# A change to a kernel

A Trainium2 kernel in Tile. Each change is traced through the code before it is run; then its result is given, and at the end why.

## The inputs

The reference program's inputs, by name, type and shape:

~~~text
x: float32 [16, 128, 256]
ctx_2048: float32 [16, 128, 256]
L0_attn_Wq: float32 [256, 2048]
L0_attn_bq: float32 [2048]
L0_attn_Wcmp: float32 [256, 1]
L0_attn_bcmp: float32 [1]
L0_attn_Wk: float32 [256, 128]
L0_attn_bk: float32 [128]
L0_attn_Wv: float32 [256, 128]
L0_attn_bv: float32 [128]
L0_attn_Wlk: float32 [256, 2048]
L0_attn_blk: float32 [2048]
L0_attn_Wlv: float32 [256, 2048]
L0_attn_blv: float32 [2048]
L0_attn_qn_w: float32 [128]
L0_attn_kn_w: float32 [128]
L0_attn_Wo: float32 [2048, 256]
L0_attn_bo: float32 [256]
L0_xattn_Wq: float32 [256, 256]
L0_xattn_bq: float32 [256]
L0_xattn_Wkv: float32 [256, 512]
L0_xattn_bkv: float32 [512]
L0_xattn_Wp: float32 [256, 256]
L0_xattn_bp: float32 [256]
L0_ffn_w_gate_up: float32 [2048, 256]
L0_ffn_w_down: float32 [256, 1024]
L1_attn_Wq: float32 [256, 256]
L1_attn_Wk: float32 [256, 256]
L1_attn_Wv: float32 [256, 256]
L1_attn_Wo: float32 [256, 256]
L1_xattn_context_lens: int32 [1]
L1_xattn_Wq: float32 [256, 256]
L1_xattn_bq: float32 [256]
L1_xattn_gq: float32 [256]
L1_xattn_Wk: float32 [256, 256]
L1_xattn_bk: float32 [256]
L1_xattn_gk: float32 [256]
L1_xattn_Wv: float32 [256, 256]
L1_xattn_bv: float32 [256]
L1_xattn_Wk_img: float32 [256, 256]
L1_xattn_bk_img: float32 [256]
L1_xattn_gk_img: float32 [256]
L1_xattn_Wv_img: float32 [256, 256]
L1_xattn_bv_img: float32 [256]
L1_xattn_Wo: float32 [256, 256]
L1_xattn_bo: float32 [256]
L1_ffn_gate_w: float32 [16, 256]
L1_ffn_w1: float32 [16, 352, 256]
L1_ffn_w2: float32 [16, 256, 176]
L1_ffn_shared_w1: float32 [704, 256]
L1_ffn_shared_w2: float32 [256, 352]
~~~

## The kernel

This version passes the check below. Parts that the changes do not touch are left out, as marked.

~~~python
import math
from contextlib import ExitStack
import numpy as np
import concourse.bass as bass
import concourse.tile as tile
from concourse import mybir
from concourse._compat import with_exitstack
from concourse.masks import make_identity
F32 = mybir.dt.float32
BF16 = mybir.dt.bfloat16
U8 = mybir.dt.uint8
U16 = mybir.dt.uint16
AF = mybir.ActivationFunctionType
ALU = mybir.AluOpType
AX = mybir.AxisListType
PSUM = bass.MemoryType.PSUM
P = 128
HID = 256
NB = 16
NT = NB * P
NG = 4
G = 512
NEG = -1e30
ROUND = 12582912.0
def bc(ap, axis, n):
    a = ap.unsqueeze(axis)
    shape = list(a.shape)
    shape[axis] = n
    return a.to_broadcast(shape)
@with_exitstack
def decoder(ctx: ExitStack, tc: tile.TileContext, w: dict, out: bass.AP):
    nc = tc.nc
    const = ctx.enter_context(tc.tile_pool(name="const", bufs=1))
    stat = ctx.enter_context(tc.tile_pool(name="stat", bufs=4))
# ... lines 35 to 37 left out
    xT = [const.tile([P, 2, G], F32, name=f"xT{g}") for g in range(NG)]
    xs = [const.tile([P, HID], F32, name=f"x{t}") for t in range(NB)]
    xT_dram = w["xT"].rearrange("(k p) n -> p k n", p=P)
    for g in range(NG):
        nc.sync.dma_start(out=xT[g], in_=xT_dram[:, :, g * G : (g + 1) * G])
    ctxT_dram = w["ctxT"].rearrange("(k p) n -> p k n", p=P)
    def xTt(t, k):
        return xT[t // 4][:, k, (t % 4) * P : (t % 4 + 1) * P]
    ident = const.tile([P, P], F32, name="ident")
    make_identity(nc, ident)
    ident16 = const.tile([P, P], BF16, name="ident16")
    nc.vector.tensor_copy(ident16, ident)
    causal = const.tile([P, P], F32, name="causal")
    nc.gpsimd.memset(causal, 0.0)
    nc.gpsimd.affine_select(
        out=causal, in_=causal, compare_op=ALU.is_ge, fill=NEG, base=0, pattern=[[-1, P]], channel_multiplier=1
# ... lines 54 to 56 left out
    eps6 = const.tile([P, 1], F32, name="eps6")
    nc.gpsimd.memset(eps6, 1e-6)
    def load_w(pool, name, engine=None):
        ap = w[name]
        k, n = ap.shape[0] // P, ap.shape[1]
        t = pool.tile([P, k, n], F32, name=f"w_{name}")
        (engine or nc.sync).dma_start(out=t, in_=ap.rearrange("(k p) n -> p k n", p=P))
        return t
    def load_row(pool, ap, name, tag=None, bufs=None):
        n = ap.shape[0]
        kw = {} if tag is None else {"tag": tag, "bufs": bufs}
        t = pool.tile([P, n], F32, name=name, **kw)
        nc.gpsimd.dma_start(out=t, in_=ap.partition_broadcast(P))
        return t
    def pad_heads(dst, src, j, i, d):
        nc.gpsimd.memset(dst, 0.0)
        nc.vector.tensor_copy(dst[:, :, :, 0:d], src.rearrange("p (j i d) -> p i j d", j=j, i=i))
    def rsqrt(dst, src, scale, eps):
        nc.scalar.activation(dst, src, AF.Ln, bias=eps, scale=scale)
        nc.scalar.activation(dst, dst, AF.Exp, scale=-0.5)
    def layernorm(g, psum, tag, last=False):
        mv = stat.tile([P, 4, 2], F32, tag="ln_mv", name="ln_mv")
        for i in range(4):
            st = stat.tile([P, 6], F32, tag="ln_st", name="ln_st")
            nc.vector.bn_stats(out=st, in_=xs[4 * g + i])
            nc.vector.bn_aggr(out=mv[:, i, :], in_=st)
        rstd = stat.tile([P, 4], F32, tag="ln_rstd", name="ln_rstd")
        rsqrt(rstd, mv[:, :, 1], 1.0, eps5)
        for i in range(4):
            t = 4 * g + i
            nc.vector.tensor_scalar(
                xs[t], xs[t], mv[:, i, 0:1], rstd[:, i : i + 1], ALU.subtract, ALU.mult
            )
            if last:
                nc.sync.dma_start(out=out[t * P : (t + 1) * P, :], in_=xs[t])
        if last:
            return
        for k in range(2):
            pt = psum.tile([P, 4, P], F32, tag=tag, name="ln_pt")
            for i in range(4):
                nc.tensor.transpose(pt[:, i, :], xs[4 * g + i][:, k * P : (k + 1) * P], ident)
            nc.scalar.copy(xT[g][:, k, :], pt.rearrange("p a b -> p (a b)"))
    def split3(a, parts):
        for n, part in enumerate(parts):
            nc.vector.tensor_copy(part, a)
            if n < 2:
# ... lines 103 to 116 stand in the diff
        bk_c = load_row(pool, w["L0_attn_bk"], "bk_c")
# ... lines 118 to 151 stand in the diff
                (a[:, 1, :], sin, gain[:, 0:32], scale),
                (b[:, 0, :], sin, gain[:, 32:64], -scale),
# ... lines 154 to 166 stand in the diff
            ta, tb = ta[:, :nh], tb[:, :nh]
            nc.vector.tensor_tensor(ta, bc(y[:, :, 0:32], 2, 2), bc(a, 1, nh), ALU.mult)
            nc.gpsimd.tensor_tensor(tb, bc(y[:, :, 32:64], 2, 2), bc(b, 1, nh), ALU.mult)
            nc.vector.tensor_tensor(
                dst[:, :, 0:64],
                ta.rearrange("p h a b -> p h (a b)"),
# ... lines 173 to 347 stand in the diff
        vq = pool.tile([P, NB, HID], BF16, name="vq")
        sv = pool.tile([P, 2], F32, name="sv")
        wq = load_w(pool, "L0_xattn_Wq")
        bq = load_row(pool, w["L0_xattn_bq"], "bq_x")
        wp = load_w(pool, "L0_xattn_Wp")
        bp = load_row(pool, w["L0_xattn_bp"], "bp")
        rows3 = [pool.tile([P, 16, 64], BF16, name=f"rows3_{i}") for i in range(2)]
        for t in rows3:
            nc.gpsimd.memset(t, 0.0)
        def quantised(wk, lhsT, weights, bias, scale, psum, tag):
            pq = psum.tile([P, 16, 16], F32, tag=tag, name="pq")
            for k in range(2):
                nc.tensor.matmul(
                    pq.rearrange("p h d -> p (h d)"), lhsT=lhsT(k), rhs=weights[:, k, :], start=k == 0, stop=k == 1
                )
            a = wk.tile([P, 16, 16], F32, tag="qa", name="qa", bufs=2)
            nc.vector.tensor_tensor(a, pq, bias.rearrange("p (h d) -> p h d", h=16), ALU.add)
            s = stat.tile([P, 16], F32, tag="qs", name="qs")
            nc.vector.tensor_reduce(s, a, AX.X, ALU.max, apply_absolute_value=True)
            nc.vector.tensor_scalar(s, s, scale / 127.0, 1e-8, ALU.mult, ALU.max)
            r = stat.tile([P, 16], F32, tag="qr", name="qr")
            nc.vector.reciprocal(r, s)
            if scale != 1.0:
                nc.vector.tensor_scalar_mul(r, r, scale)
            nc.gpsimd.tensor_tensor(a, a, bc(r, 2, 16), ALU.mult)
            return a, s
        def transposed3(rows, psum, tag):
            pt = psum.tile([P, 8, P], BF16, tag=tag, name="pt3")
            for i in range(8):
                nc.tensor.transpose(pt[:, i, :], rows[:, 2 * i : 2 * i + 2, :].rearrange("p h d -> p (h d)"), ident16)
            return pt
        with tc.tile_pool(name="l0x_1", bufs=1) as p1, tc.tile_pool(name="l0x_p0", bufs=2, space=PSUM) as ps0:
            ctxT = p1.tile([P, 2, NT], F32, name="ctxT")
            for g in range(NG):
                nc.sync.dma_start(out=ctxT[:, :, g * G : (g + 1) * G], in_=ctxT_dram[:, :, g * G : (g + 1) * G])
            wkv = load_w(p1, "L0_xattn_Wkv")
            bkv = load_row(p1, w["L0_xattn_bkv"], "bkv_x")
# ... lines 385 to 388 left out
            for c in range(2):
                for g in range(NG):
                    pv = ps0.tile([P, G], F32, tag="pv", name="pv")
                    for k in range(2):
                        nc.tensor.matmul(
                            pv,
                            lhsT=wkv[:, k, HID + c * P : HID + (c + 1) * P],
                            rhs=ctxT[:, k, g * G : (g + 1) * G],
# ... lines 397 to 399 left out
                    nc.scalar.activation(vT[:, c, g * G : (g + 1) * G], pv, AF.Identity, bias=bv[:, c : c + 1])
            nc.vector.tensor_reduce(sv, vT, AX.X, ALU.max, apply_absolute_value=True)
            nc.vector.tensor_scalar(sv, sv, 1.0 / 127.0, 1e-8, ALU.mult, ALU.max)
            rv = stat.tile([P, 2], F32, tag="rv", name="rv")
            nc.vector.reciprocal(rv, sv)
            for c in range(2):
                nc.vector.tensor_scalar(vT[:, c], vT[:, c], rv[:, c : c + 1], ROUND, ALU.mult, ALU.add)
                nc.vector.tensor_scalar(vqT[:, c], vT[:, c], ROUND, None, ALU.subtract)
            for t4 in range(NG):
                pt = ps0.tile([P, 4, 2, P], BF16, tag="pt3", name="ptv")
                for i in range(4):
                    for c in range(2):
                        at = t4 * G + (i // 2) * 2 * P
                        keys = vqT[:, c, at : at + 2 * P].rearrange("p (w j) -> p j w", j=2)
                        nc.tensor.transpose(pt[:, i, c, :], keys[:, i % 2, :], ident16)
                nc.scalar.copy(vq[:, 4 * t4 : 4 * t4 + 4, :].rearrange("p t (c d) -> p t c d", c=2), pt)
            for t in range(NB + 1):
                if t < NB:
# ... lines 418 to 423 left out
                if t > 0:
                    pt = transposed3(rows3[(t - 1) % 2], ps0, "pt3")
# ... lines 426 to 432 left out
        for h in range(16):
            at = slice(16 * (h % 8), 16 * (h % 8) + 16)
# ... lines 435 to 440 left out
        wk = ph.enter_context(tc.tile_pool(name="l0x_k", bufs=2))
        ps = ph.enter_context(tc.tile_pool(name="l0x_ps", bufs=1, space=PSUM))
        def queries(t):
# ... lines 444 to 448 left out
            qT = qz[t % 4]
            pt = transposed3(rows, ps, "misc")
# ... lines 451 to 460 left out
        def scores(gp, i, u, half, hh, st):
            qT, sq = groups[gp][0][u]
            s = ps.tile([P, 2, G], F32, tag="s", name="s", bufs=3)
            for c in range(2):
                at = (2 * half + c) * G
                nc.tensor.matmul(s[:, c, :], lhsT=qT[:, hh, i, :], rhs=kT[:, i, at : at + G], start=True, stop=True)
            nc.vector.tensor_scalar(
                st["e"][hh][:, half, :],
                s.rearrange("p a b -> p (a b)"),
                sq[:, 2 * i + hh : 2 * i + hh + 1],
                None,
                ALU.mult,
                ALU.max,
                accum_out=st["mx"][:, hh, half : half + 1],
            )
        def exponent(st):
            nm = stat.tile([P, 2], F32, tag="snm", name="snm")
            nc.vector.tensor_reduce(nm, st["mx"], AX.X, ALU.max, negate=True)
            st["nm"] = stat.tile([P, 2], F32, tag="snl", name="snl")
            nc.scalar.activation(st["nm"], nm, AF.Identity, bias=ln255)
        def weights8(gp, i, u, hh, st):
            a = wk.tile([P, 2 * G], U16, tag="a", name="a", bufs=4)
            nc.scalar.activation(
# ... lines 484 to 486 left out
                bias=st["nm"][:, hh : hh + 1],
                accum_out=groups[gp][1][:, u, 2 * i + hh : 2 * i + hh + 1],
            )
            at = wk.tile([P, 8, P], U16, tag="at", name="at", bufs=3)
# ... lines 491 to 528 left out
        steps = [(gp, i, u) for gp in range(NB // 2) for i in range(8) for u in range(2)]
        states, aTs, os = {}, {}, {}
        turns = {(7, 0): (0, 3), (7, 1): (3, 6), (8, 0): (6, 8), (8, 1): (8, 11), (9, 0): (11, 13), (9, 1): (13, 16)}
        with tc.manual_schedule(engines={mybir.EngineType.PE}):
# ... lines 533 to 538 left out
                        "mx": stat.tile([P, 2, 2], F32, tag="smx", name="smx"),
# ... lines 540 to 574 left out
        wk = ph.enter_context(tc.tile_pool(name="l0f_k", bufs=2))
        ps = ph.enter_context(tc.tile_pool(name="l0f_ps", bufs=2, space=PSUM))
# ... lines 577 to 595 left out
                py = ps.tile([P, HID], F32, tag="py", name="py")
# ... lines 597 to 605 left out
        sc = psum.tile([P, 4, P], F32, tag="sc", name="sc", bufs=3)
# ... lines 607 to 612 left out
        nm = stat.tile([P, 4], F32, tag="nm", name="nm")
        nc.vector.tensor_reduce(nm, sc, AX.X, ALU.max, negate=True)
# ... lines 615 to 619 left out
        pt = psum.tile([P, 4, P], F32, tag="tp", name="tp", bufs=2)
# ... lines 621 to 634 left out
        pt = psum.tile([P, 2, P], F32, tag="tp", name="tp_o", bufs=2)
# ... lines 636 to 639 left out
        py = psum.tile([P, HID], F32, tag="tp", name="py", bufs=2)
# ... lines 641 to 656 left out
            rs = stat.tile([P, nh], F32, tag="rs", name="rs")
# ... lines 658 to 670 left out
    with ExitStack() as ph:
        pool = ph.enter_context(tc.tile_pool(name="l1a", bufs=1))
        wk = ph.enter_context(tc.tile_pool(name="l1a_k", bufs=2))
        ps = ph.enter_context(tc.tile_pool(name="l1a_ps", bufs=2, space=PSUM))
# ... lines 675 to 677 left out
        for dst, nm in ((wqP, "L1_attn_WqT"), (wkP, "L1_attn_WkT")):
# ... lines 679 to 682 left out
        wo = load_w(pool, "L1_attn_WoT")
        group = {}
        def inputs_a(t):
# ... lines 686 to 691 left out
                        pp = ps.tile([P, G], F32, tag="proj", name="proj")
# ... lines 693 to 704 left out
            pp = ps.tile([P, HID], F32, tag="proj", name="proj_v")
# ... lines 706 to 714 left out
    with ExitStack() as ph:
        pool = ph.enter_context(tc.tile_pool(name="l1x", bufs=1))
        wk = ph.enter_context(tc.tile_pool(name="l1x_k", bufs=2))
        ps = ph.enter_context(tc.tile_pool(name="l1x_ps", bufs=2, space=PSUM))
        padded = {}
        for nm in ("Wq", "Wk_img"):
            src = load_w(pool, f"L1_xattn_{nm}")
            padded[nm] = pool.tile([P, 2, 4, 4, 32], F32, name=f"P_{nm}")
            for k in range(2):
                pad_heads(padded[nm][:, k], src[:, k], 4, 4, 16)
        for nm in ("bq", "bk_img", "gq", "gk_img"):
            src = load_row(pool, w[f"L1_xattn_{nm}"], f"r_{nm}")
            padded[nm] = pool.tile([P, 4, 4, 32], F32, name=f"P_{nm}")
# ... lines 728 to 730 left out
        wo = load_w(pool, "L1_xattn_Wo")
        bv = load_row(pool, w["L1_xattn_bv_img"], "bv_img")
        bo = load_row(pool, w["L1_xattn_bo"], "bo1")
        for t in range(NB):
            nc.gpsimd.tensor_tensor(xs[t], xs[t], bo, ALU.add)
        def normed(lhsT, weights, bias, gain, tag):
            pp = ps.tile([P, G], F32, tag="proj", name="proj")
            for k in range(2):
                nc.tensor.matmul(
                    pp, lhsT=lhsT(k), rhs=weights[:, k].rearrange("p i j d -> p (i j d)"), start=k == 0, stop=k == 1
                )
            a = wk.tile([P, G], F32, tag="na", name="na")
            nc.vector.tensor_tensor(a, pp, bias.rearrange("p i j d -> p (i j d)"), ALU.add)
            sq = wk.tile([P, G], F32, tag="nsq", name="nsq")
            ss = stat.tile([P, 1], F32, tag="nss", name="nss")
            nc.scalar.activation(sq, a, AF.Square, accum_out=ss)
            rs = stat.tile([P, 1], F32, tag="nrs", name="nrs")
            rsqrt(rs, ss, 1.0 / HID, eps6)
            nc.vector.scalar_tensor_tensor(a, a, rs, gain.rearrange("p i j d -> p (i j d)"), ALU.mult, ALU.mult)
            pt = ps.tile([P, 4, P], F32, tag="proj", name="pt_n")
            for i in range(4):
                nc.tensor.transpose(pt[:, i, :], a[:, i * P : (i + 1) * P], ident)
            aT = wk.tile([P, 4, P], F32, tag=tag, name=tag)
            nc.scalar.copy(aT, pt)
            return aT
        def inputs_x(t):
# ... lines 757 to 760 left out
            qT = normed(lambda k: xTt(t, k), padded["Wq"], padded["bq"], padded["gq"], "qT")
            kT = normed(ctx_t, padded["Wk_img"], padded["bk_img"], padded["gk_img"], "kT")
            pp = ps.tile([P, HID], F32, tag="proj", name="proj_v")
# ... lines 764 to 772 left out
    with ExitStack() as ph:
        pool = ph.enter_context(tc.tile_pool(name="l1f", bufs=1))
        wk = ph.enter_context(tc.tile_pool(name="l1f_k", bufs=2))
        ps = ph.enter_context(tc.tile_pool(name="l1f_ps", bufs=2, space=PSUM))
        NE, IE, IS = 16, 176, 352
# ... lines 778 to 783 left out
        wd = load_w(pool, "L1_ffn_w2T")
        wsd = pool.tile([P, 3, HID], F32, name="wsd")
# ... lines 786 to 789 left out
        for part in range(3):
            o = own[32 * part : 32 * part + 32]
            for base, step, cm in ((0, 1, -IE), (IE - 1, -1, IE)):
                nc.gpsimd.affine_select(
                    out=o, in_=o, compare_op=ALU.is_ge, fill=0.0, base=base, pattern=[[step, NR]], channel_multiplier=cm
# ... lines 795 to 799 left out
        for t in range(NB):
            pl = ps.tile([P, NE], F32, tag="gate", name="pl")
            for k in range(2):
                nc.tensor.matmul(pl, lhsT=xTt(t, k), rhs=wr[:, k, :], start=k == 0, stop=k == 1)
            nm = stat.tile([P, 1], F32, tag="rnm", name="rnm")
            nc.vector.tensor_reduce(nm, pl, AX.X, ALU.max, negate=True)
            pr = wk.tile([P, NE + 2], F32, tag="pr", name="pr")
            nc.vector.memset(pr[:, NE:], -1.0)
            s = stat.tile([P, 1], F32, tag="rsum", name="rsum")
            nc.scalar.activation(pr[:, 0:NE], pl, AF.Exp, bias=nm, accum_out=s)
            nc.vector.reciprocal(s, s)
            nc.vector.tensor_scalar(pr[:, 0:NE], pr[:, 0:NE], s, None, ALU.mult)
            t8 = stat.tile([P, 8], F32, tag="rt8", name="rt8")
            nc.vector.max(out=t8, in_=pr)
            nc.vector.memset(t8[:, 6:8], -1.0)
            rep = wk.tile([P, NE + 2], F32, tag="rrep", name="rrep")
            nc.vector.match_replace(out=rep, in_to_replace=t8, in_values=pr, imm_value=-2.0)
            cmb = wk.tile([P, NE], F32, tag="cmb", name="cmb")
            nc.vector.scalar_tensor_tensor(cmb, rep[:, 0:NE], -1.5, pr[:, 0:NE], ALU.is_lt, ALU.mult)
            split3(cmb, [cmb3[t % 2][:, part, 0:NE] for part in range(3)])
            pt = ps.tile([96, P], BF16, tag="up", name="pt_r")
            nc.tensor.transpose(pt, cmb3[t % 2].rearrange("p a b -> p (a b)"), ident16)
            nc.vector.tensor_copy(share[:, t * P : (t + 1) * P], pt)
        def gated(g, rows, gate, up, spread=None):
            pgu = []
            for wt, tag in ((gate, "gate"), (up, "up")):
                pp = ps.tile([P, G], F32, tag=tag, name=tag)
                for k in range(2):
                    nc.tensor.matmul(pp[:rows], lhsT=wt[:, k, :], rhs=xT[g][:, k, :], start=k == 0, stop=k == 1)
                pgu.append(pp)
            h = wk.tile([P, G], F32, tag="h", name="h", bufs=NI + 3 + 3)
            nc.scalar.activation(h[:rows], pgu[0][:rows], AF.Silu)
            nc.vector.tensor_tensor(h[:rows], h[:rows], pgu[1][:rows], ALU.mult)
            if spread is not None:
                psh = ps.tile([P, G], F32, tag="share", name="psh")
                nc.tensor.matmul(psh, lhsT=spread, rhs=share[:, g * G : (g + 1) * G], start=True, stop=True)
                nc.vector.tensor_tensor(h, h, psh, ALU.mult)
            return h
        for g in range(NG):
            parts = []
            for i in range(3):
                at, rows = i * P, min(P, IS - i * P)
                h = gated(g, rows, wsh[:, :, at : at + rows], wsh[:, :, IS + at : IS + at + rows])
                parts.append((h, wsd[:rows, i, :], rows))
            for i in range(NI):
                at = slice(i * P, (i + 1) * P)
                parts.append((gated(g, P, wg[:, :, at], wu[:, :, at], own[:, at]), wd[:, i, :], P))
            for i4 in range(4):
                t = 4 * g + i4
                py = ps.tile([P, HID], F32, tag="py", name="py")
                for n, (h, wt, rows) in enumerate(parts):
                    nc.tensor.matmul(
                        py, lhsT=h[:rows, i4 * P : (i4 + 1) * P], rhs=wt, start=n == 0, stop=n == len(parts) - 1
                    )
                nc.vector.tensor_tensor(xs[t], xs[t], py, ALU.add)
# ... lines 855 to 861 stand in the diff
]
def _rope_tables():
    inv = np.float32(1.0) / np.float32(10000.0) ** (np.arange(32, dtype=np.float32) * np.float32(2.0 / 64))
    tok = np.arange(P, dtype=np.float32)[:, None] * inv[None, :]
    end = (4 * (np.arange(P) % 32) + 3).astype(np.float32)[:, None] * inv[None, :]
    return np.stack([np.cos(tok), np.sin(tok), np.cos(end), np.sin(end)], axis=1).astype(np.float32)
def kernel(**inputs):
    import concourse.bacc as bacc
    from concourse.bass_utils import run_bass_kernel_spmd
    a = {k: np.asarray(v) for k, v in inputs.items()}
    x = a["x"].reshape(NT, HID)
    arrays = {n: a[n] for n in _NAMES}
    arrays["x"] = x
# ... lines 875 to 880 stand in the diff
    for n in ("Wq", "Wk", "Wv", "Wo"):
        arrays[f"L1_attn_{n}T"] = a[f"L1_attn_{n}"].T
    w1 = a["L1_ffn_w1"]
    half = w1.shape[1] // 2
    arrays["L1_ffn_w1g"] = w1[:, :half].reshape(-1, HID).T
    arrays["L1_ffn_w1u"] = w1[:, half:].reshape(-1, HID).T
    arrays["L1_ffn_w2T"] = a["L1_ffn_w2"].transpose(0, 2, 1).reshape(-1, HID)
    arrays["L1_ffn_gate_wT"] = a["L1_ffn_gate_w"].T
    arrays["L1_ffn_shared_w1T"] = a["L1_ffn_shared_w1"].T
    arrays["L1_ffn_shared_w2T"] = a["L1_ffn_shared_w2"].T
    nc = bacc.Bacc("TRN2", target_bir_lowering=False, num_devices=1)
    feed, aps = {}, {}
    for n, v in arrays.items():
        v = np.ascontiguousarray(v)
        feed[f"in_{n}"] = v
        aps[n] = nc.dram_tensor(f"in_{n}", v.shape, mybir.dt.from_np(v.dtype), kind="ExternalInput").ap()
    out = nc.dram_tensor("out", (NT, HID), F32, kind="ExternalOutput").ap()
    with tile.TileContext(nc) as tc:
        decoder(tc, aps, out)
    r = run_bass_kernel_spmd(nc, [feed], core_ids=[0])
    return r.results[0]["out"].reshape(NB, P, HID)
~~~

## The check

Each version is built for the chip and then run in the instruction-level simulator with its race detector on. The run must end, and the outputs must be finite and agree with the reference within bounds. A version can fail by a data race, a semaphore race, a deadlock, NaN or inf, wrong values, a read of memory that it has not written, or a refusal by the build. The simulator fills memory that was never written with NaN and refuses most reads of bytes that still belong to an earlier tile. Tile gives a tile its slot at its first write; tiles of one tag take their slots in the order in which the code first writes them, while other ready work may be reordered; a deadlock over slots is found when the kernel is built.

## Change 1, to the kernel above

~~~diff
--- before.py
+++ after.py
@@ -103,14 +103,13 @@
                 nc.vector.tensor_tensor(a, a, part, ALU.subtract)
     NH, D = 16, 128
     NC4 = P // 4
+    NK = NC4 + P
     with ExitStack() as ph:
         pool = ph.enter_context(tc.tile_pool(name="l0a", bufs=1))
-        wp = ph.enter_context(tc.tile_pool(name="l0a_w", bufs=2))
         wk = ph.enter_context(tc.tile_pool(name="l0a_k", bufs=2))
+        ps = ph.enter_context(tc.tile_pool(name="l0a_ps", bufs=2, space=PSUM))
         wcmp = pool.tile([P, 2, 1], F32, name="wcmp")
         nc.sync.dma_start(out=wcmp, in_=w["L0_attn_Wcmp"].rearrange("(k p) n -> p k n", p=P))
-        wk_c = load_w(pool, "L0_attn_Wk")
-        wv_c = load_w(pool, "L0_attn_Wv")
         rope_t = pool.tile([P, 4, 32], F32, name="rope_t")
         nc.sync.dma_start(out=rope_t, in_=w["rope"])
         bcmp = load_row(pool, w["L0_attn_bcmp"], "bcmp")
@@ -118,34 +117,44 @@
         bv_c = load_row(pool, w["L0_attn_bv"], "bv_c")
         qn = load_row(pool, w["L0_attn_qn_w"], "qn")
         kn = load_row(pool, w["L0_attn_kn_w"], "kn")
-        bo = load_row(pool, w["L0_attn_bo"], "bo0")
-        def head_weights(hg):
+        wts, bias = {}, {}
+        for hg in range(4):
             cols = slice(hg * G, (hg + 1) * G)
-            got = {}
-            for nm in ("Wq", "Wlk", "Wlv"):
-                t = wp.tile([P, 2, G], F32, tag=nm, name=f"{nm}_{hg}")
+            for nm in ("Wlk", "Wq", "Wlv"):
+                t = wts[nm, hg] = pool.tile([P, 2, G], F32, name=f"{nm}_{hg}")
                 nc.sync.dma_start(
                     out=t, in_=w[f"L0_attn_{nm}"].rearrange("(k p) n -> p k n", p=P)[:, :, cols]
                 )
-                got[nm] = t
-            for nm in ("bq", "blk", "blv"):
-                got[nm] = load_row(wp, w[f"L0_attn_{nm}"][cols], f"{nm}_{hg}", tag=nm, bufs=2)
-            t = wp.tile([P, 4, HID], F32, tag="Wo", name=f"Wo_{hg}")
+            for nm in ("blk", "bq"):
+                bias[nm, hg] = load_row(pool, w[f"L0_attn_{nm}"][cols], f"{nm}_{hg}")
+            if hg == 0:
+                wk_c = load_w(pool, "L0_attn_Wk")
+                wv_c = load_w(pool, "L0_attn_Wv")
+            t = wts["Wo", hg] = pool.tile([P, 4, HID], F32, name=f"Wo_{hg}")
             nc.sync.dma_start(out=t, in_=w["L0_attn_Wo"][cols, :].rearrange("(h p) n -> p h n", p=P))
-            got["Wo"] = t
-            return got
-        hw = head_weights(0)
+        blv = pool.tile([P, NH], F32, name="blv")
+        nc.gpsimd.dma_start(out=blv, in_=w["L0_attn_blv2"])
+        bo = load_row(pool, w["L0_attn_bo"], "bo0")
         for t in range(NB):
             nc.sync.dma_start(out=xs[t], in_=w["x"][t * P : (t + 1) * P, :])
-        causal_c = pool.tile([P, NC4], F32, name="causal_c")
-        nc.gpsimd.memset(causal_c, 0.0)
-        nc.gpsimd.affine_select(
-            out=causal_c, in_=causal_c, compare_op=ALU.is_ge, fill=NEG, base=-3, pattern=[[-4, NC4]], channel_multiplier=1
-        )
+        mask = pool.tile([P, 2, NK], BF16, name="mask")
+        nc.gpsimd.memset(mask, 0.0)
+        for h in range(2):
+            for cols, base, step in ((slice(0, NC4), -3, -4), (slice(NC4, NK), 0, -1)):
+                nc.gpsimd.affine_select(
+                    out=mask[:, h, cols],
+                    in_=mask[:, h, cols],
+                    compare_op=ALU.is_ge,
+                    fill=NEG,
+                    base=base,
+                    pattern=[[step, cols.stop - cols.start]],
+                    channel_multiplier=1,
+                )
+        gains = pool.tile([P, 64], F32, name="gains")
+        nc.vector.tensor_tensor(gains, qn[:, 64:128], kn[:, 64:128], ALU.mult)
         def rope_tables(gain, at, scale, name):
             a = pool.tile([P, 2, 32], F32, name=f"{name}_a")
             b = pool.tile([P, 2, 32], F32, name=f"{name}_b")
-            r = pool.tile([P, 64], F32, name=f"{name}_r")
             cos, sin = rope_t[:, at, :], rope_t[:, at + 1, :]
             for o, s, wt, k in (
                 (a[:, 0, :], cos, gain[:, 0:32], scale),
@@ -154,13 +163,13 @@
                 (b[:, 1, :], cos, gain[:, 32:64], scale),
             ):
                 nc.vector.scalar_tensor_tensor(o, s, k, wt, ALU.mult, ALU.mult)
-            nc.vector.tensor_scalar_mul(r, gain[:, 64:128], scale)
-            return a, b, r
-        rope_q = rope_tables(qn, 0, 1.0 / math.sqrt(D), "rq")
-        rope_k = rope_tables(kn, 0, 1.0, "rk")
-        rope_c = rope_tables(kn, 2, 1.0, "rc")
+            return a, b
+        nc.vector.tensor_scalar_mul(gains, gains, 1.0 / math.sqrt(D))
+        rope_q = rope_tables(qn, 0, 1.0, "rq")
+        rope_k = rope_tables(kn, 0, 1.0 / math.sqrt(D), "rk")
+        rope_c = rope_tables(kn, 2, 1.0 / math.sqrt(D), "rc")
         def rope(dst, y, tables):
-            a, b, r = tables
+            a, b = tables
             nh = y.shape[1]
             ta = wk.tile([P, 4, 2, 32], F32, tag="rope_a", name="rope_a")
             tb = wk.tile([P, 4, 2, 32], F32, tag="rope_b", name="rope_b")
@@ -173,175 +182,239 @@
                 tb.rearrange("p h a b -> p h (a b)"),
                 ALU.add,
             )
-            nc.gpsimd.tensor_tensor(dst[:, :, 64:128], y[:, :, 64:128], bc(r, 1, nh), ALU.mult)
         entT = pool.tile([P, 2, NB * NC4], F32, name="entT")
         ckT = pool.tile([P, NB * NC4], F32, name="ckT")
-        cv = pool.tile([NC4, NB, D], F32, name="cv")
         wcmp_b = pool.tile([P, 2, P], F32, name="wcmp_b")
         nc.vector.tensor_copy(wcmp_b, wcmp.to_broadcast([P, 2, P]))
-        with tc.tile_pool(name="l0a_p0", bufs=2, space=PSUM) as ps0:
-            for g in range(NG):
-                pl = ps0.tile([P, NC4 * 4, 4], F32, tag="pl", name="pl")
-                for k in range(2):
-                    nc.tensor.matmul(
-                        pl.rearrange("p c r -> p (c r)"), lhsT=wcmp_b[:, k, :], rhs=xT[g][:, k, :], start=k == 0, stop=k == 1
-                    )
-                lg = wk.tile([P, P, 4], F32, tag="big0", name="lg")
-                nc.vector.tensor_scalar(lg, pl, bcmp, None, ALU.add)
-                mx = wk.tile([P, P], F32, tag="mx0", name="mx0")
-                nc.vector.tensor_reduce(mx, lg, AX.X, ALU.max)
-                nc.vector.tensor_tensor(lg, lg, bc(mx, 2, 4), ALU.subtract)
-                nc.scalar.activation(lg, lg, AF.Exp)
-                nc.vector.tensor_reduce(mx, lg, AX.X, ALU.add)
-                nc.vector.reciprocal(mx, mx)
-                nc.vector.tensor_tensor(lg, lg, bc(mx, 2, 4), ALU.mult)
-                for k in range(2):
-                    we = wk.tile([P, P, 4], F32, tag="big1", name="we")
-                    nc.gpsimd.tensor_tensor(we, lg, xT[g][:, k, :].rearrange("p (c r) -> p c r", r=4), ALU.mult)
-                    nc.vector.tensor_reduce(entT[:, k, g * P : (g + 1) * P], we, AX.X, ALU.add)
-                pk = ps0.tile([P, D], F32, tag="pk", name="pk")
-                for k in range(2):
-                    nc.tensor.matmul(
-                        pk, lhsT=entT[:, k, g * P : (g + 1) * P], rhs=wk_c[:, k, :], start=k == 0, stop=k == 1
-                    )
-                ck = wk.tile([P, 1, D], F32, tag="ck", name="ck")
-                nc.vector.tensor_tensor(ck[:, 0, :], pk, bk_c, ALU.add)
-                sq = wk.tile([P, D], F32, tag="cksq", name="cksq")
-                ss = stat.tile([P, 1], F32, tag="ckss", name="ckss")
-                nc.scalar.activation(sq, ck[:, 0, :], AF.Square, accum_out=ss)
-                rs = stat.tile([P, 1], F32, tag="ckrs", name="ckrs")
-                rsqrt(rs, ss, 1.0 / D, eps6)
-                nc.vector.tensor_scalar(ck, ck, rs, None, ALU.mult)
-                ckr = wk.tile([P, 1, D], F32, tag="ckr", name="ckr")
-                rope(ckr, ck, rope_c)
-                pt = ps0.tile([P, P], F32, tag="pt0", name="pt0")
-                nc.tensor.transpose(pt, ckr[:, 0, :], ident)
-                nc.scalar.copy(ckT[:, g * P : (g + 1) * P], pt)
-                pv = ps0.tile([NC4, 4, D], F32, tag="pv0", name="pv0")
-                for i in range(4):
-                    at = (4 * g + i) * NC4
-                    for k in range(2):
-                        nc.tensor.matmul(
-                            pv[:, i, :], lhsT=entT[:, k, at : at + NC4], rhs=wv_c[:, k, :], start=k == 0, stop=k == 1
-                        )
-                nc.vector.tensor_tensor(cv[:, 4 * g : 4 * g + 4, :], pv, bc(bv_c[:NC4], 1, 4), ALU.add)
-        for t in range(NB):
-            nc.gpsimd.tensor_tensor(xs[t], xs[t], bo, ALU.add)
-        ps = ph.enter_context(tc.tile_pool(name="l0a_ps", bufs=2, space=PSUM))
-        def stage1(hg, b, wts):
-            proj = []
-            for nm, bn in (("Wq", "bq"), ("Wlk", "blk"), ("Wlv", "blv")):
-                pp = ps.tile([P, 4, D], F32, tag="proj", name="proj")
-                for k in range(2):
-                    nc.tensor.matmul(
-                        pp.rearrange("p h d -> p (h d)"), lhsT=xTt(b, k), rhs=wts[nm][:, k, :], start=k == 0, stop=k == 1
-                    )
-                t = wk.tile([P, 4, D], F32, tag=f"raw_{nm}", name=f"raw_{nm}", bufs=3 if nm == "Wlv" else 2)
-                nc.vector.tensor_tensor(t, pp, wts[bn].rearrange("p (h d) -> p h d", h=4), ALU.add)
-                proj.append(t)
-            q, lk, lv = proj
-            ss = stat.tile([P, 2, 4], F32, tag="rms_ss", name="rms_ss")
-            for n, t in enumerate((q, lk)):
-                sq = wk.tile([P, 4, D], F32, tag="sq", name="sq")
-                nc.scalar.activation(sq, t, AF.Square)
-                nc.vector.tensor_reduce(ss[:, n, :], sq, AX.X, ALU.add)
-            rs = stat.tile([P, 2, 4], F32, tag="rms_rs", name="rms_rs")
+        cvz = [pool.tile([P, 4, D], F32, name=f"cvz{n}") for n in range(3)]
+        for t in cvz:
+            nc.gpsimd.memset(t, 0.0)
+        def entries(g):
+            pl = ps.tile([P, NC4 * 4, 4], F32, tag="proj", name="pl")
+            for k in range(2):
+                nc.tensor.matmul(
+                    pl.rearrange("p c r -> p (c r)"), lhsT=wcmp_b[:, k, :], rhs=xT[g][:, k, :], start=k == 0, stop=k == 1
+                )
+            lg = wk.tile([P, P, 4], F32, tag="big0", name="lg", bufs=1)
+            nc.vector.tensor_scalar(lg, pl, bcmp, None, ALU.add)
+            mx = wk.tile([P, P], F32, tag="mx0", name="mx0", bufs=1)
+            nc.vector.tensor_reduce(mx, lg, AX.X, ALU.max)
+            nc.vector.tensor_tensor(lg, lg, bc(mx, 2, 4), ALU.subtract)
+            nc.scalar.activation(lg, lg, AF.Exp)
+            nc.vector.tensor_reduce(mx, lg, AX.X, ALU.add)
+            nc.vector.reciprocal(mx, mx)
+            nc.vector.tensor_tensor(lg, lg, bc(mx, 2, 4), ALU.mult)
+            for k in range(2):
+                we = wk.tile([P, P, 4], F32, tag="big1", name="we", bufs=1)
+                nc.gpsimd.tensor_tensor(we, lg, xT[g][:, k, :].rearrange("p (c r) -> p c r", r=4), ALU.mult)
+                nc.vector.tensor_reduce(entT[:, k, g * P : (g + 1) * P], we, AX.X, ALU.add)
+        def entry_keys(g):
+            pk = ps.tile([P, D], F32, tag="proj", name="pk")
+            for k in range(2):
+                nc.tensor.matmul(
+                    pk, lhsT=entT[:, k, g * P : (g + 1) * P], rhs=wk_c[:, k, :], start=k == 0, stop=k == 1
+                )
+            ck = wk.tile([P, 1, D], F32, tag="ck", name="ck", bufs=1)
+            nc.vector.tensor_tensor(ck[:, 0, :], pk, bk_c, ALU.add)
+            sq = wk.tile([P, D], F32, tag="cksq", name="cksq", bufs=1)
+            ss = stat.tile([P, 1], F32, tag="ckss", name="ckss")
+            nc.scalar.activation(sq, ck[:, 0, :], AF.Square, accum_out=ss)
+            rs = stat.tile([P, 1], F32, tag="ckrs", name="ckrs")
             rsqrt(rs, ss, 1.0 / D, eps6)
-            rot = []
-            for n, (t, tab) in enumerate(((q, rope_q), (lk, rope_k))):
-                nc.gpsimd.tensor_tensor(t, t, bc(rs[:, n, :], 2, D), ALU.mult)
-                r = wk.tile([P, 4, D], F32, tag=f"rot{n}", name=f"rot{n}")
-                rope(r, t, tab)
-                rot.append(r)
-            return rot[0], rot[1], lv
-        def stage2(b, q, lk):
-            qkT = []
-            for n, t in enumerate((q, lk)):
+            nc.vector.tensor_scalar(ck, ck, rs, None, ALU.mult)
+            rope(ck, ck, rope_c)
+            nc.vector.tensor_tensor(ck[:, 0, 64:128], ck[:, 0, 64:128], gains, ALU.mult)
+            return ck
+        def entry_keysT(g, ck):
+            pt = ps.tile([P, P], F32, tag="tp", name="pt0")
+            nc.tensor.transpose(pt, ck[:, 0, :], ident)
+            nc.scalar.copy(ckT[:, g * P : (g + 1) * P], pt)
+        def entry_values(b):
+            pv = ps.tile([P, D], F32, tag="tp", name="pv0")
+            for k in range(2):
+                ent = wk.tile([P, 4, NC4], F32, tag="ent", name="ent")
+                nc.gpsimd.tensor_copy(ent, bc(entT[:, k, b * NC4 : (b + 1) * NC4], 1, 4))
+                nc.tensor.matmul(
+                    pv, lhsT=ent.rearrange("p a b -> p (a b)"), rhs=wv_c[:, k, :], start=k == 0, stop=k == 1
+                )
+            for h in range(4):
+                r = slice(NC4 * h, NC4 * h + NC4)
+                nc.vector.tensor_tensor(cvz[b % 3][r, h, :], pv[r], bv_c[r], ALU.add)
+        def project(b, hg, nm):
+            pp = ps.tile([P, 4, D], F32, tag="proj", name="proj")
+            for k in range(2):
+                nc.tensor.matmul(
+                    pp.rearrange("p h d -> p (h d)"), lhsT=xTt(b, k), rhs=wts[nm, hg][:, k, :], start=k == 0, stop=k == 1
+                )
+            return pp
+        def normed(b, hg, st, nm, bn, n):
+            pp = project(b, hg, nm)
+            t = st[nm] = wk.tile([P, 4, D], F32, tag=f"raw_{nm}", name=f"raw_{nm}")
+            nc.vector.tensor_tensor(t, pp, bias[bn, hg].rearrange("p (h d) -> p h d", h=4), ALU.add)
+            sq = wk.tile([P, 4, D], F32, tag="sq", name="sq")
+            nc.scalar.activation(sq, t, AF.Square)
+            nc.vector.tensor_reduce(st["ss"][:, n, :], sq, AX.X, ALU.add)
+            rope(t, t, (rope_k, rope_q)[n])
+            if n == 0:
+                nc.gpsimd.tensor_tensor(t[:, :, 64:128], t[:, :, 64:128], bc(gains, 1, 4), ALU.mult)
+        def norms(st):
+            rs = st["rs"] = stat.tile([P, 2, 4], F32, tag="rms_rs", name="rms_rs")
+            rsqrt(rs, st["ss"], 1.0 / D, eps6)
+            nc.gpsimd.tensor_tensor(st["Wlk"], st["Wlk"], bc(rs[:, 0, :], 2, D), ALU.mult)
+        def values(b, hg, st):
+            pp = project(b, hg, "Wlv")
+            t = st["Wlv"] = wk.tile([P, 4, D], F32, tag="raw_Wlv", name="raw_Wlv", bufs=3)
+            nc.scalar.copy(t, pp)
+        def transposed(b, st):
+            kT = st["kT"] = wk.tile([P, 4, NK], F32, tag="kT", name="kT")
+            nc.gpsimd.tensor_copy(kT[:, :, 0:NC4], bc(ckT[:, b * NC4 : (b + 1) * NC4], 1, 4))
+            qT = st["qT"] = wk.tile([P, 4, P], F32, tag="qT", name="qT")
+            for nm, dst in (("Wlk", kT[:, :, NC4:NK]), ("Wq", qT)):
                 pt = ps.tile([P, 4, P], F32, tag="tp", name="tp_qk")
                 for h in range(4):
-                    nc.tensor.transpose(pt[:, h, :], t[:, h, :], ident)
-                tt = wk.tile([P, 4, P], F32, tag=f"qkT{n}", name=f"qkT{n}")
-                nc.scalar.copy(tt, pt)
-                qkT.append(tt)
-            qT, kT = qkT
-            pc = ps.tile([P, 4, NC4], F32, tag="sc", name="pc")
-            pl = ps.tile([P, 4, P], F32, tag="sc", name="pl")
+                    nc.tensor.transpose(pt[:, h, :], st[nm][:, h, :], ident)
+                nc.scalar.copy(dst, pt)
+        def scores(st):
+            sc = ps.tile([P, 2, G], F32, tag="sc", name="sc", bufs=1)
+            for j in range(2):
+                nc.tensor.matmul(
+                    sc[:, j, 0 : 2 * NK], lhsT=ident16, rhs=mask.rearrange("p a b -> p (a b)"), start=True, stop=False
+                )
+                for h in range(2):
+                    nc.tensor.matmul(
+                        sc[:, j, h * NK : (h + 1) * NK],
+                        lhsT=st["qT"][:, 2 * j + h, :],
+                        rhs=st["kT"][:, 2 * j + h, :],
+                        start=False,
+                        stop=h == 1,
+                    )
+            by_head = sc[:, :, 0 : 2 * NK].rearrange("p j (h k) -> p j h k", h=2)
+            rq = st["rs"][:, 1, :]
+            pair = rq.rearrange("p (j h) -> p j h", j=2)
+            cs = wk.tile([P, 4, NC4], F32, tag="csc", name="csc")
+            nc.vector.tensor_tensor(
+                cs.rearrange("p (j h) k -> p j h k", j=2), by_head[:, :, :, 0:NC4], bc(pair, 3, NC4), ALU.mult
+            )
+            nm = stat.tile([P, 4], F32, tag="lm", name="lm")
+            nc.vector.tensor_reduce(
+                nm.rearrange("p (j h) -> p j h", j=2), by_head[:, :, :, NC4:NK], AX.X, ALU.max, negate=True
+            )
+            nc.vector.tensor_tensor(nm, nm, rq, ALU.mult)
+            sums = stat.tile([P, 2, 4], F32, tag="sums", name="sums")
+            pls = st["pls"] = wk.tile([P, 4, P], F32, tag="pls", name="pls")
             for h in range(4):
-                nc.tensor.matmul(pc[:, h, :], lhsT=qT[:, h, :], rhs=ckT[:, b * NC4 : (b + 1) * NC4], start=True, stop=True)
-            for h in range(4):
-                nc.tensor.matmul(pl[:, h, :], lhsT=qT[:, h, :], rhs=kT[:, h, :], start=True, stop=True)
-            sc = wk.tile([P, 4, NC4], F32, tag="csc", name="csc")
-            nc.vector.tensor_tensor(sc, pc, bc(causal_c, 1, 4), ALU.add)
+                nc.scalar.activation(
+                    pls[:, h, :],
+                    by_head[:, h // 2, h % 2, NC4:NK],
+                    AF.Exp,
+                    bias=nm[:, h : h + 1],
+                    scale=rq[:, h : h + 1],
+                    accum_out=sums[:, 1, h : h + 1],
+                )
             t8 = stat.tile([P, 4, 8], F32, tag="t8", name="t8")
             rep = wk.tile([P, 4, NC4], F32, tag="crep", name="crep")
             for h in range(4):
-                nc.vector.max(out=t8[:, h, :], in_=sc[:, h, :])
+                nc.vector.max(out=t8[:, h, :], in_=cs[:, h, :])
                 nc.vector.match_replace(
-                    out=rep[:, h, :], in_to_replace=t8[:, h, :], in_values=sc[:, h, :], imm_value=-3e38
+                    out=rep[:, h, :], in_to_replace=t8[:, h, :], in_values=cs[:, h, :], imm_value=-3e38
                 )
             m = stat.tile([P, 4], F32, tag="cm", name="cm")
-            nc.vector.tensor_scalar_max(m, t8[:, :, 0], NEG * 1e-5)
-            nc.vector.tensor_tensor(sc, sc, bc(m, 2, NC4), ALU.subtract)
-            nc.scalar.activation(sc, sc, AF.Exp)
-            pcs = wk.tile([P, 4, NC4], F32, tag="pcs", name="pcs")
-            nc.vector.scalar_tensor_tensor(pcs, rep, -2e38, sc, ALU.is_lt, ALU.mult)
-            s = stat.tile([P, 4], F32, tag="csum", name="csum")
-            nc.vector.tensor_reduce(s, pcs, AX.X, ALU.add)
-            nc.vector.tensor_scalar(s, s, 1e-9, 2.0, ALU.max, ALU.mult)
-            nc.vector.reciprocal(s, s)
-            nc.gpsimd.tensor_tensor(pcs, pcs, bc(s, 2, NC4), ALU.mult)
-            sl = wk.tile([P, 4, P], F32, tag="lsc", name="lsc")
-            nc.vector.tensor_tensor(sl, pl, bc(causal, 1, 4), ALU.add)
-            nm = stat.tile([P, 4], F32, tag="lm", name="lm")
-            nc.vector.tensor_reduce(nm, sl, AX.X, ALU.max, negate=True)
-            ls = stat.tile([P, 4], F32, tag="lsum", name="lsum")
-            pls = wk.tile([P, 4, P], F32, tag="pls", name="pls")
-            for h in range(4):
-                nc.scalar.activation(
-                    pls[:, h, :], sl[:, h, :], AF.Exp, bias=nm[:, h : h + 1], accum_out=ls[:, h : h + 1]
-                )
-            nc.vector.tensor_scalar_mul(ls, ls, 2.0)
-            nc.vector.reciprocal(ls, ls)
-            nc.gpsimd.tensor_tensor(pls, pls, bc(ls, 2, P), ALU.mult)
-            return pcs, pls
-        def stage3(b, pcs, pls, lv, wo):
+            nc.vector.tensor_scalar_max(m, t8[:, :, 0], NEG * 1e-15)
+            nc.vector.tensor_tensor(cs, cs, bc(m, 2, NC4), ALU.subtract)
+            nc.scalar.activation(cs, cs, AF.Exp)
+            pcs = st["pcs"] = wk.tile([P, 4, NC4], F32, tag="pcs", name="pcs")
+            nc.vector.scalar_tensor_tensor(pcs, rep, -2e38, cs, ALU.is_lt, ALU.mult)
+            nc.vector.tensor_reduce(sums[:, 0, :], pcs, AX.X, ALU.add)
+            nc.vector.tensor_scalar_max(sums, sums, 1e-9)
+            nc.vector.reciprocal(sums, sums)
+            nc.gpsimd.tensor_tensor(pls, pls, bc(sums[:, 1, :], 2, P), ALU.mult)
+            nc.gpsimd.tensor_tensor(pcs, pcs, bc(sums[:, 0, :], 2, NC4), ALU.mult)
+        def weightsT(st):
             pt = ps.tile([P, 4, P], F32, tag="tp", name="tp_p")
             for h in range(4):
-                nc.tensor.transpose(pt[:, h, :], pls[:, h, :], ident)
-            plT = wk.tile([P, 4, P], F32, tag="plT", name="plT")
-            nc.scalar.copy(plT, pt)
-            pt = ps.tile([NC4, 4, P], F32, tag="tp", name="tp_c")
-            for h in range(4):
-                nc.tensor.transpose(pt[:, h, :], pcs[:, h, :], ident)
-            pcT = wk.tile([NC4, 4, P], F32, tag="pcT", name="pcT")
-            nc.vector.tensor_copy(pcT, pt)
+                nc.tensor.transpose(pt[:, h, :], st["pls"][:, h, :], ident)
+            st["plT"] = wk.tile([P, 4, P], F32, tag="plT", name="plT")
+            nc.scalar.copy(st["plT"], pt)
+            pt = ps.tile([P, P], F32, tag="tp", name="tp_c")
+            nc.tensor.transpose(pt, st["pcs"].rearrange("p h c -> p (h c)"), ident)
+            st["pcT"] = wk.tile([P, P], F32, tag="pcT", name="pcT")
+            nc.vector.tensor_copy(st["pcT"], pt)
+        def contexts(b, st):
             pm = ps.tile([P, 4, P], F32, tag="pm", name="pm", bufs=1)
             for h in range(4):
-                nc.tensor.matmul(pm[:, h, :], lhsT=lv[:, h, :], rhs=plT[:, h, :], start=True, stop=False)
-                nc.tensor.matmul(pm[:, h, :], lhsT=cv[:, b, :], rhs=pcT[:, h, :], start=False, stop=True)
-            mT = wk.tile([P, 4, P], F32, tag="mT", name="mT")
-            nc.scalar.copy(mT, pm)
-            po = ps.tile([P, HID], F32, tag="po", name="po", bufs=1)
+                nc.tensor.matmul(pm[:, h, :], lhsT=st["Wlv"][:, h, :], rhs=st["plT"][:, h, :], start=True, stop=False)
+                nc.tensor.matmul(pm[:, h, :], lhsT=cvz[b % 3][:, h, :], rhs=st["pcT"], start=False, stop=True)
+            st["mT"] = wk.tile([P, 4, P], F32, tag="mT", name="mT")
+            nc.scalar.activation(st["mT"], pm, AF.Copy, scale=0.5)
+        outs = {}
+        def output(b, hg, st):
+            if hg == 0:
+                outs[b] = ps.tile([P, HID], F32, tag="po", name="po", bufs=1)
             for h in range(4):
-                nc.tensor.matmul(po, lhsT=mT[:, h, :], rhs=wo[:, h, :], start=h == 0, stop=h == 3)
-            nc.vector.tensor_tensor(xs[b], xs[b], po, ALU.add)
-        steps = [(hg, b) for hg in range(4) for b in range(NB)]
-        weights = {0: hw}
-        s1, s2 = {}, {}
-        for n in range(len(steps) + 2):
-            if n < len(steps):
-                hg, b = steps[n]
-                if b == 0 and hg < 3:
-                    weights[hg + 1] = head_weights(hg + 1)
-                s1[n] = stage1(hg, b, weights[hg])
-            if 0 <= n - 1 < len(steps):
-                q, lk, lv = s1.pop(n - 1)
-                s2[n - 1] = (*stage2(steps[n - 1][1], q, lk), lv)
-            if 0 <= n - 2 < len(steps):
-                hg, b = steps[n - 2]
-                stage3(b, *s2.pop(n - 2), weights[hg]["Wo"])
-                if hg == 3 and b % 4 == 3:
-                    layernorm(b // 4, ps, "tp")
+                nc.tensor.matmul(
+                    outs[b],
+                    lhsT=st["mT"][:, h, :],
+                    rhs=wts["Wo", hg][:, h, :],
+                    start=hg == 0 and h == 0,
+                    stop=hg == 3 and h == 3,
+                )
+            if hg == 3:
+                nc.vector.tensor_tensor(xs[b], xs[b], outs.pop(b), ALU.add)
+        def output_bias():
+            pb = ps.tile([P, HID], F32, tag="po", name="pb", bufs=1)
+            for h in range(NH):
+                rep = wk.tile([P, P], F32, tag="blv_b", name="blv_b")
+                nc.gpsimd.tensor_copy(rep, blv[:, h : h + 1].to_broadcast([P, P]))
+                nc.tensor.matmul(pb, lhsT=rep, rhs=wts["Wo", h // 4][:, h % 4, :], start=h == 0, stop=h == NH - 1)
+            nc.vector.scalar_tensor_tensor(bo, pb, 0.5, bo, ALU.mult, ALU.add)
+            for t in range(NB):
+                nc.gpsimd.tensor_tensor(xs[t], xs[t], bo, ALU.add)
+        steps = [(b, hg) for b in range(NB) for hg in range(4)]
+        states, cks = {}, {}
+        def at(n):
+            return (*steps[n], states[n]) if 0 <= n < len(steps) else None
+        with tc.manual_schedule(engines={mybir.EngineType.PE}):
+            entries(0)
+            for n in range(len(steps) + 6):
+                if n < len(steps):
+                    states[n] = {"ss": stat.tile([P, 2, 4], F32, tag="rms_ss", name="rms_ss")}
+                new, before, third, fourth = (at(n - i) for i in range(4))
+                if new:
+                    normed(*new, "Wlk", "blk", 0)
+                if fourth:
+                    output(*fourth)
+                if n == 6:
+                    output_bias()
+                if n == 1:
+                    cks[0] = entry_keys(0)
+                if before:
+                    transposed(before[0], before[2])
+                if new:
+                    normed(*new, "Wq", "bq", 1)
+                    norms(new[2])
+                if n == 1:
+                    entry_keysT(0, cks.pop(0))
+                if before:
+                    scores(before[2])
+                if third:
+                    weightsT(third[2])
+                if new:
+                    values(*new)
+                if n % 4 == 1 and n // 4 < NB:
+                    entry_values(n // 4)
+                g, r = (n + 10) // 16, (n + 10) % 16
+                if 1 <= g < NG:
+                    if r == 0:
+                        entries(g)
+                    elif r == 2:
+                        cks[g] = entry_keys(g)
+                    elif r == 4:
+                        entry_keysT(g, cks.pop(g))
+                if third:
+                    contexts(third[0], third[2])
+                if n - 5 >= 0 and (n - 5) % 16 == 15:
+                    layernorm((n - 5) // 16, ps, "tp")
+                states.pop(n - 3, None)
     with ExitStack() as ph:
         pool = ph.enter_context(tc.tile_pool(name="l0x", bufs=1))
         kT = pool.tile([P, 8, NT], BF16, name="kT")
@@ -855,7 +928,7 @@
             layernorm(g, ps, "py", last=True)
 _NAMES = [
     "L0_attn_Wq", "L0_attn_bq", "L0_attn_Wcmp", "L0_attn_bcmp", "L0_attn_Wk", "L0_attn_bk", "L0_attn_Wv",
-    "L0_attn_bv", "L0_attn_Wlk", "L0_attn_blk", "L0_attn_Wlv", "L0_attn_blv", "L0_attn_qn_w", "L0_attn_kn_w",
+    "L0_attn_bv", "L0_attn_Wlk", "L0_attn_blk", "L0_attn_Wlv", "L0_attn_qn_w", "L0_attn_kn_w",
     "L0_attn_Wo", "L0_attn_bo", "L0_xattn_Wq", "L0_xattn_bq", "L0_xattn_Wkv", "L0_xattn_bkv", "L0_xattn_Wp",
     "L0_xattn_bp", "L1_xattn_Wq", "L1_xattn_bq", "L1_xattn_gq", "L1_xattn_Wk_img", "L1_xattn_bk_img",
     "L1_xattn_gk_img", "L1_xattn_Wv_img", "L1_xattn_bv_img", "L1_xattn_Wo", "L1_xattn_bo",
@@ -875,6 +948,7 @@
     arrays["xT"] = x.T
     arrays["rope"] = _rope_tables()
     arrays["ctxT"] = a["ctx_2048"].reshape(NT, HID).T
+    arrays["L0_attn_blv2"] = a["L0_attn_blv"].reshape(-1, P).T
     arrays["L0_xattn_bv2"] = a["L0_xattn_bkv"][HID:].reshape(2, P).T
     arrays["L0_ffn_gu"] = a["L0_ffn_w_gate_up"].T
     arrays["L0_ffn_d"] = a["L0_ffn_w_down"].T
~~~

### Trace

1. Hunks in diff order.
 - Pools: `wp` goes. `ps` (PSUM, bufs=2) opens at the start of the phase. `NK` = 32 + 128 = 160.
 - Weights: all four head groups become resident in `wts` and `bias`. `blv` is [P, 16], from the new input `L0_attn_blv2`.
 - Masks: `causal_c` is replaced by the bf16 `mask` [P, 2, 160]. `gains` is new.
 - Rope: `r` is dropped and scales move to the key side. The rope is now called in place.
 - Entries: `entT` and `ckT` are filled by `entries`, `entry_keys` and `entry_keysT`. `cv` becomes three `cvz` tiles filled by `entry_values`.
 - Stages: `normed`, `norms`, `values`, `transposed`, `scores`, `weightsT`, `contexts`, `output`, `output_bias`.
 - Loop: 64 steps (b, hg) plus 6 drain trips, with PE under `manual_schedule`.
 - Host: `L0_attn_blv` leaves `_NAMES`, and the transposed `L0_attn_blv2` enters.

2. PSUM space. Tags: `proj` 2 banks, `tp` 2, `sc` [P, 2, 512] F32 = 4096 bytes = 2 banks at bufs=1, `pm` 1, `po` 1. The sum is 8 of 8 banks. The old inner pool `l0a_p0` is gone, so nothing else of this phase is live in PSUM. It fits.

3. SBUF space. Resident weights take 4 × 16384 = 65536 bytes per partition and the two bias rows 4 × 4096 = 16384. The rest of `pool` is about 21 KiB, `wk` about 55 KiB, and `xT` plus `xs` 32 KiB. The total is about 190 KiB against roughly 208 KiB usable, a margin well over 5 KiB.

4. The score accumulation. For each `j`, the mask matmul writes columns 0:320 of bank `j` with `start=True`. Two fp32 matmuls follow with `start=False`, on columns 0:160 and 160:320. Does the second head lose its mask? The Trainium skill's PSUM page says a matmul without the first flag adds where the written bit is set. The mask matmul set all 320 columns, and no other start comes between. 320 columns fit in 512. `stop=h == 1` sits on the matmul that writes the second half, and the same page says the last flag has no effect on the chip.

5. Algebra. Rope is linear, so applying it before the norm is valid. `st["ss"]` comes from `sq`, which reads `t` before the in-place rope. The tail gain qn·kn/√D goes once onto the keys, both local and compressed, and the query tail gets none. `nm` = −max(raw) is multiplied by `rq`, and Exp uses `scale=rq`, which matches because `rq` is positive. The 1/2 moves to `scale=0.5` in `contexts`. Masked values of −1e30·`rq` stay far below the floor of −1e15. The values agree.

6. The value bias. Local weights sum to 1, so half of blv·Wo belongs in `bo`; `scalar_tensor_tensor(bo, pb, 0.5, bo, ...)` does that. `pb` takes the single `po` slot at n = 6. On that trip `output` runs first on step 3 (b 0, hg 3), whose `tensor_tensor(xs[b], ...)` reads `outs[0]` and frees the slot. `outs[1]` starts at n = 7. That order has no cycle.

7. Slot lifetimes. `raw_Wlv` (bufs=3) holds steps n, n−1, n−2 at trip n. `contexts` of n−3 ran at trip n−1, which closes the reuse. `pls` holds n−1 and n−2 while `weightsT` reads n−2: two of two. `mT` holds n−3 (read) and n−2 (written after it). `raw_Wlk` holds n and n−1. `rms_rs` is read one trip later with 4 buffers. All have a slot.

8. Compressed entries, first trips: who writes `ckT` before its first read? The only writer is `nc.scalar.copy(ckT[:, g * P : (g + 1) * P], pt)` in `entry_keysT`. The only reader is in `transposed`: `nc.gpsimd.tensor_copy(kT[:, :, 0:NC4], bc(ckT[:, b * NC4 : (b + 1) * NC4], 1, 4))`.
 - n = 0: `new` is step 0 and `before` is None, so there is no read.
 - n = 1: `before` = `at(0)` = (0, 0, states[0]). The code runs `normed` for Wlk, then `cks[0] = entry_keys(0)`, which only fills `ck`. Next comes `transposed(before[0], before[2])`, which reads `ckT[:, 0:32]`. Only after `normed` for Wq and `norms` does `if n == 1: entry_keysT(0, cks.pop(0))` write `ckT[:, 0:128]`.

9. Can anything close that? `entries(0)` before the loop writes only `entT`, and `ckT` has no memset. The old code filled `ckT` in the group loop before any stage. Dependencies follow traced program order, so the read has no earlier write to wait for; the later ScalarE write would instead be ordered after the read. Reordering cannot repair it. On every schedule the GpSimd copy for block 0 reads bytes of `ckT` that nobody has written.

10. Consequence. Columns 0:32 of `kT` for step 0 feed `scores` as `rhs`, so NaN would follow if the run went on. The unwritten read itself comes first, and this tile has not even had a first write when it is read.

11. Later groups. `(n + 10) // 16` gives entries(1) at n = 6, keys at 8 and `entry_keysT` at 10. Block 4 is step 16, first read at n = 17. Groups 2 and 3 follow 16 and 32 trips later, again ahead of their reads. Only group 0 is late.

12. Values and layernorm. `entry_values(0)` runs at n = 1 and `contexts` of step 0 at n = 2. `cvz[b % 3]` is rewritten at 4b + 13, after its last read at 4b + 5. The quadrant slices 32h:32h+32 match between `pv`, `bv_c` and `cvz`. `layernorm(0)` runs at n = 20, after step 15's output at 18, and `layernorm(3)` at n = 68, within 70 trips. Sound.

13. Weighing. One fault was found and it is certain: at n = 1 `transposed` reads `ckT` before `entry_keysT(0, ...)` writes it. The forecast is a failure by a read of never-written memory, met before any NaN could reach an output. A builder refusal of the same read would have the same cause.

Verdict before the run: it reads memory that it has not written, or goes out of bounds (chance of passing: 3 in 100).

### Result

The version read memory that it had not written, or went out of bounds.

~~~text
RuntimeError: Attempt to read data for sbuf tensor ckT_233 (id: 75) accessed memory that's uninitialized
~~~

## Trying a fix

Steps 8 and 9 found this fault. The message's `ckT_233` (id 75) is the `ckT` tile that `transposed` copies at n = 1, before `entry_keysT(0, ...)` fills it. A repair must put that write ahead of the copy in traced order; groups 1 to 3 already comply.

~~~diff
--- before.py
+++ after.py
@@ -387,5 +387,5 @@
                     output_bias()
                 if n == 1:
-                    cks[0] = entry_keys(0)
+                    entry_keysT(0, entry_keys(0))
                 if before:
                     transposed(before[0], before[2])
@@ -393,6 +393,4 @@
                     normed(*new, "Wq", "bq", 1)
                     norms(new[2])
-                if n == 1:
-                    entry_keysT(0, cks.pop(0))
                 if before:
                     scores(before[2])
~~~

The transpose and ScalarE copy now fill `ckT[:, 0:128]` before `transposed` reads columns 0:32. TensorE waits for `ck`, whose inputs need only earlier matmuls, so no cycle arises. `pt0` takes a `tp` slot earlier, ahead of `transposed`, and its copy frees it; space is unchanged. The remaining risk is a fault hidden behind the first, in the mixed mask and score accumulation or the value entries. Both read as sound, so a pass is likely. Chance of passing: 88 in 100.

The patched version passed the check.

The pass confirms that `ckT` is written before `transposed` copies it and that no further fault shows; the patched version was not run on a chip. The patch cures the fault. It gives up the gap the change left between `entry_keys(0)` and its transpose, where TensorE had the transposes of step 0 and the Wq projection of step 1. Calling both right after `entries(0)`, before the loop, would also put write before read.

## Why change 1 failed

The deciding rule is that dependencies follow traced program order: a read traced before its producer has nothing to wait for. In the old kernel the whole group loop filled `ckT` before any stage ran. A chip would be harmed too: leftover SBUF bytes would serve as compressed keys for block 0, head group 0, and their scores enter the selection and the softmax.

The trace in hindsight. Steps 8 and 9 decided it: step 8 by running n = 0 and n = 1 in program order, step 9 by closing the ways out. The result agrees with step 10, that the unwritten read is met before any NaN. The pass of the patched version, which only moves the group 0 calls, bears out the forecast of a single fault. The recount agrees on 8 PSUM banks, about 190 KiB of SBUF, group 1 written at n = 10 against a first read at n = 17, and `layernorm(3)` at n = 68 of trips 0 to 69.

To carry over. When a preparation loop that filled a whole tile is broken up and woven into a software pipeline, list for each piece the trip and the place within the trip of its write, and compare with the first consumer, group 0 above all, since its calls are placed by hand apart from the regular pattern.
